# Layer-normalised multi-head cross-attention with output projection, bias and residual

A Trainium2 kernel in raw Bass, and a series of changes to it. Each change is traced through the code, then its result is given.

The kernel handles four batches of 512 tokens with 16 heads of width 16, taken as four units of four heads per batch. A first phase normalises both inputs on the vector engine, transposes and projects on the tensor engine, and splits queries and keys into three bf16 parts that the sync engine writes to DRAM and reloads as stacked rows. A second phase computes row maxima, scores, exponentials on the scalar engine and value products, while gpsimd prepares the negated maxima and the value tiles. A last phase multiplies by the reciprocals of the row sums on gpsimd, applies the output projection on the tensor engine, and adds the input on the vector engine before the stores. The eight PSUM banks are shared by all phases under several names, and only explicit semaphore counts order the engines and the DMAs.

## The inputs

The reference program's inputs, by name, type and shape:

~~~text
x: float32 [4, 512, 256]
ctx_1024: float32 [4, 512, 256]
L0_xattn_ln_q_g: float32 [256]
L0_xattn_ln_q_b: float32 [256]
L0_xattn_ln_k_g: float32 [256]
L0_xattn_ln_k_b: float32 [256]
L0_xattn_ln_v_g: float32 [256]
L0_xattn_ln_v_b: float32 [256]
L0_xattn_w_q: float32 [256, 256]
L0_xattn_w_k: float32 [256, 256]
L0_xattn_w_v: float32 [256, 256]
L0_xattn_w_fc: float32 [256, 256]
L0_xattn_b_fc: float32 [256]
~~~

## The kernel

This version passes the check below.

~~~python
from contextlib import ExitStack
import concourse.bass as bass
from concourse import mybir
F32 = mybir.dt.float32
BF16 = mybir.dt.bfloat16
ALU = mybir.AluOpType
ACT = mybir.ActivationFunctionType
AX = mybir.AxisListType
P = 128
B, S, DM = 4, 512, 256
HEADS, HD = 16, 16
G = 4
UNITS = HEADS // G
T = S // P
FT = DM // P
ROWS = 6 * HD
MROWS = 3
TILES = T * G
QUADS = T * UNITS
TAIL = TILES * UNITS - 20
LEAD = 24
EPS = 1e-5
SCALE = float(HD) ** -0.5
QPARTS = ((0, 0, 3), (3, 1, 2), (5, 2, 1))
DMA = 16
def build(nc, x, ctx_in, wq, wk, wv, wfc, ln_cols, b_fc, eye, out):
    with ExitStack() as stack:
        def sb(name, shape, dt=F32):
            return stack.enter_context(nc.sbuf_tensor(name, shape, dt))
        def sem(name):
            return stack.enter_context(nc.semaphore(name))
        q_rows = nc.dram_tensor("q_rows", (B, 2, 6, HD, HEADS // 2, S), BF16, kind="Internal").ap()
        k_rows = nc.dram_tensor("k_rows", (B, 2, 6, HD, HEADS // 2, S), BF16, kind="Internal").ap()
        unit_out = nc.dram_tensor("unit_out", (B, UNITS, G, 32, S), F32, kind="Internal").ap()
        recip_rows = nc.dram_tensor("recip_rows", (B - 1, HEADS, S), F32, kind="Internal").ap()
        ident = sb("ident", [P, P])
        ident_b = sb("ident_b", [P, P], BF16)
        w_sb = {n: sb("w_" + n, [P, FT, DM]) for n in ("q", "k", "v", "fc")}
        lnc = sb("lnc", [P, 6, FT])
        bias = sb("bias", [P, DM])
        eps = sb("eps", [P, 1])
        warm = sb("warm", [P, 1])
        heat = sb("heat", [P, S], BF16)
        xin = sb("xin", [P, B * T, DM])
        cin = sb("cin", [P, B * T, DM])
        xn = sb("xn", [P, 2, T, DM])
        stats = sb("stats", [P, 2 * T, 6])
        mv = sb("mv", [P, 2 * T, 2])
        std = sb("std", [P, 2 * T])
        newton = sb("newton", [P, 4, 2 * T])
        rstd = sb("rstd", [P, 2 * T])
        lnT = sb("lnT", [P, 3, FT, S])
        parts = sb("parts", [P, 4, 3, S], BF16)
        rest = sb("rest", [P, 2, S])
        v_all = sb("v_all", [P, B * T, DM])
        qs = sb("qs", [P, UNITS, G, S], BF16)
        ks = sb("ks", [P, UNITS, G, S], BF16)
        neg_max = sb("neg_max", [P, 4, G, T])
        m_rest = sb("m_rest", [P, 2, G * T])
        m_parts = sb("m_parts", [P, 2, MROWS, G * T], BF16)
        m_rows = sb("m_rows", [MROWS * G * T, 2, P], BF16)
        v_st = sb("v_st", [P, UNITS, T, G, 32])
        zeros = sb("zeros", [P, T * G * HD])
        probs = sb("probs", [P, 4, G, S])
        o_sb = sb("o_sb", [P, 2, S])
        heads_out = cin[:, :, :].rearrange("p a b -> p (a b)").rearrange("p (h t) -> p h t", h=2)
        sums = sb("sums", [P, B - 1, S // 8])
        recips = sb("recips", [P, B - 1, S // 8])
        r_all = sb("r_all", [P, 2, B * S])
        ctxT = sb("ctxT", [P, 2, 2, S])
        ps = stack.enter_context(nc.psum_tensor("ps", [P, 8, S], F32))
        trn = [ps[:, k] for k in (0, 1, 2, 3)]
        prj = [ps[:, k] for k in (4, 5, 6, 7)]
        vps, vps_last = [ps[:, k] for k in (4, 5)], [ps[:, k] for k in (0, 6)]
        st_ps = [ps[:, k] for k in range(4)]
        mx_ps = [ps[:, 2 + 2 * k:4 + 2 * k] for k in range(2)]
        pv_ps = ps[:, 6]
        fc_ps = [[ps[:, 4], ps[:, 5]], [ps[:, 0], ps[:, 1]]]
        mt_ps = ps[:, 7, 0:P // 2].bitcast(BF16)
        s_x01, s_lx, s_lc, s_cst, s_wq, s_w = (sem("s_x01"), sem("s_lx"), sem("s_lc"), sem("s_cst"), sem("s_wq"),
                                               sem("s_w"))
        s_ib, s_eps = sem("s_ib"), sem("s_eps")
        s_bs, s_mv, s_sd, s_nw, s_xn = sem("s_bs"), sem("s_mv"), sem("s_sd"), sem("s_nw"), sem("s_xn")
        s_tr, s_tev, s_prj, s_vprj, s_vev = sem("s_tr"), sem("s_tev"), sem("s_prj"), sem("s_vprj"), sem("s_vev")
        s_p1, s_rest, s_p2, s_p3, s_xr = sem("s_p1"), sem("s_rest"), sem("s_p2"), sem("s_p3"), sem("s_xr")
        s_pw = [sem(f"s_pw{k}") for k in range(4)]
        s_load = [sem(f"s_load{g}") for g in range(UNITS)]
        s_mrow = [sem(f"s_mrow{g}") for g in range(UNITS)]
        s_ones, s_vones = sem("s_ones"), sem("s_vones")
        s_mx, s_red, s_mstep, s_mp, s_mt, s_mtev = (sem("s_mx"), sem("s_red"), sem("s_mstep"), sem("s_mp"),
                                                    sem("s_mt"), sem("s_mtev"))
        s_st, s_exp, s_vst, s_pv, s_oev = sem("s_st"), sem("s_exp"), sem("s_vst"), sem("s_pv"), sem("s_oev")
        s_ow = [sem(f"s_ow{k}") for k in range(2)]
        s_ds, s_rc, s_rw, s_rr = sem("s_ds"), sem("s_rc"), sem("s_rw"), sem("s_rr")
        s_ct, s_fc, s_fin, s_out = sem("s_ct"), sem("s_fc"), sem("s_fin"), sem("s_out")
        x_t = x.rearrange("b (t p) d -> b p t d", p=P)
        c_t = ctx_in.rearrange("b (t p) d -> b p t d", p=P)
        out_t = out.rearrange("b (t p) d -> b p t d", p=P)
        def score_bank(m, last):
            if last and m >= TAIL:
                return st_ps[m % 4], (2 if m < TAIL + 2 else 4)
            return st_ps[m % 2], 2
        s_zero, s_warm, s_heat = sem("s_zero"), sem("s_warm"), sem("s_heat")
        s_own = {e: sem("s_own_" + e) for e in ("sp", "dve", "pe")}
        def wait_alone(eng, name, semaphore, value):
            eng.wait_ge(semaphore, value)
            eng.sem_inc(s_own[name], 1)
        block = stack.enter_context(nc.Block())
        @block.sync
        def _(sp):
            def load_inputs(b):
                sp.dma_start(xin[:, bass.ts(b, T)], x_t[b]).then_inc(s_lx, DMA)
                sp.dma_start(cin[:, bass.ts(b, T)], c_t[b]).then_inc(s_lc, DMA)
            def write_parts(b, own=range(4)):
                for k in own:
                    wait_alone(sp, "sp", s_p3, 4 * b + k + 1)
                    if k < 2:
                        for row, part, n in QPARTS:
                            dst = q_rows[b, k % 2, row:row + n].rearrange("c d h t -> (d h) c t")
                            src = parts[:, k, part, :].unsqueeze(1).to_broadcast([P, n, S])
                            sp.dma_start(dst, src).then_inc(s_pw[k], DMA)
                    else:
                        for row, n in ((0, 3), (3, 2), (5, 1)):
                            dst = k_rows[b, k % 2, row:row + n].rearrange("c d h t -> (d h) c t")
                            sp.dma_start(dst, parts[:, k, 0:n, :]).then_inc(s_pw[k], DMA)
            def load_stacks(b, g):
                wait_alone(sp, "sp", s_pw[g // 2], 3 * DMA * (b + 1))
                wait_alone(sp, "sp", s_pw[2 + g // 2], 3 * DMA * (b + 1))
                for rows, dst in ((q_rows, qs), (k_rows, ks)):
                    sp.dma_start(dst[0:ROWS, g], rows[b, g // 2, :, :, bass.ts(g % 2, G)].rearrange("c d h t -> (c d) h t"))\
                      .then_inc(s_load[g], DMA)
            def write_max_rows(w, slot, par):
                wait_alone(sp, "sp", s_mtev, w + 1)
                sp.dma_start(qs[ROWS:ROWS + MROWS, slot], m_rows[:, par, :]).then_inc(s_mrow[slot], DMA)
            def store_unit(b, g):
                u = UNITS * b + g
                wait_alone(sp, "sp", s_oev, u + 1)
                sp.dma_start(unit_out[b, g].rearrange("j r t -> (j r) t"), o_sb[:, g % 2, :])\
                  .then_inc(s_ow[g % 2], DMA)
                wait_alone(sp, "sp", s_ow[g % 2], DMA * (2 * b + g // 2 + 1))
                wait_alone(sp, "sp", s_ds, 2 * DMA * u)
                rows = 64 * (g % 2)
                sp.dma_start(heads_out[rows:rows + 64, g // 2, bass.ts(b, S)], unit_out[b, g, :, 0:HD, :])\
                  .then_inc(s_ds, DMA)
                if isinstance(b, int) and b == B - 1:
                    sp.dma_start(r_all[rows:rows + 64, g // 2, bass.ts(b, S)], unit_out[b, g, :, HD:32, :])\
                      .then_inc(s_ds, DMA)
                else:
                    sp.dma_start(sums[32 * g:32 * g + 32, b, :],
                                 unit_out[b, g, :, HD, :].rearrange("j (c w) -> j c w", c=8)).then_inc(s_ds, DMA)
            def spread_recips(b):
                wait_alone(sp, "sp", s_rc, b + 1)
                sp.dma_start(recip_rows[b].rearrange("h (c w) -> (h c) w", c=8), recips[:, b, :])\
                  .then_inc(s_rw, DMA)
                wait_alone(sp, "sp", s_rw, DMA * (b + 1))
                wait_alone(sp, "sp", s_rr, 2 * DMA * b)
                for half in range(2):
                    src = recip_rows[b, bass.ts(half, HEADS // 2), :].unsqueeze(1)\
                        .to_broadcast([HEADS // 2, HD, S])
                    sp.dma_start(r_all[:, half, bass.ts(b, S)], src).then_inc(s_rr, DMA)
            def batch(b, first=False, last=False):
                for g in range(UNITS):
                    if g and not last:
                        wait_alone(sp, "sp", s_st, TILES * (UNITS * b + g))
                        load_stacks(b + 1, g - 1)
                    if g:
                        store_unit(b, g - 1)
                    if not (last and g == UNITS - 1):
                        write_max_rows(UNITS * b + g + 1, (g + 1) % UNITS, (g + 1) % 2)
                    if g == 2 and not first:
                        spread_recips(b - 1)
                if not last:
                    wait_alone(sp, "sp", s_st, TILES * UNITS * (b + 1))
                    load_stacks(b + 1, UNITS - 1)
                store_unit(b, UNITS - 1)
            sp.dma_start(xin[:, 0:2], x_t[0][:, 0:2]).then_inc(s_x01, DMA)
            sp.dma_start(xin[:, 2:T], x_t[0][:, 2:T]).then_inc(s_lx, DMA)
            sp.dma_start(ident[:, :], eye).then_inc(s_cst, DMA)
            sp.dma_start(lnc[:, :, :], ln_cols).then_inc(s_cst, DMA)
            sp.dma_start(w_sb["q"][:, :, :], wq.rearrange("(f p) n -> p f n", p=P)).then_inc(s_wq, DMA)
            sp.dma_start(cin[:, 0:T], c_t[0]).then_inc(s_lc, DMA)
            for n, w in (("k", wk), ("v", wv), ("fc", wfc)):
                sp.dma_start(w_sb[n][:, :, :], w.rearrange("(f p) n -> p f n", p=P)).then_inc(s_w, DMA)
            sp.dma_start(bias[:, :], b_fc.partition_broadcast(P)).then_inc(s_w, DMA)
            with sp.Fori(1, B) as i:
                wait_alone(sp, "sp", s_lx, DMA * i)
                wait_alone(sp, "sp", s_lc, DMA * i)
                load_inputs(i)
            write_parts(0)
            load_stacks(0, 0)
            load_stacks(0, 1)
            with sp.Fori(1, B - 1) as i:
                write_parts(i)
            load_stacks(0, 2)
            write_parts(B - 1, (0, 1))
            write_max_rows(0, 0, 0)
            write_parts(B - 1, (2, 3))
            load_stacks(0, 3)
            batch(0, first=True)
            with sp.Fori(1, B - 1) as b:
                batch(b)
            batch(B - 1, last=True)
            with sp.Fori(0, B) as b:
                for h in range(2):
                    wait_alone(sp, "sp", s_fin, 2 * b + h + 1)
                    sp.dma_start(out_t[b][:, bass.ts(h, 2)], xin[:, bass.ds(b * T + 2 * h, 2)])\
                      .then_inc(s_out, DMA)
            wait_alone(sp, "sp", s_out, DMA * 2 * B)
        @block.gpsimd
        def _(pool):
            nc.gpsimd.memset(ks[ROWS:P, :, :, :], 1.0).then_inc(s_ones, 1)
            pool.wait_ge(s_ones, 1)
            nc.gpsimd.memset(v_st[:, :, :, :, HD:32], 1.0).then_inc(s_vones, 1)
            nc.gpsimd.memset(zeros[:, :], 0.0).then_inc(s_zero, 1)
            pool.wait_ge(s_zero, 1)
            pool.wait_ge(s_w, 4 * DMA)
            def third_parts(b, own):
                for k in own:
                    pool.wait_ge(s_p2, 4 * b + k + 1)
                    nc.gpsimd.tensor_tensor(parts[:, k, 2, :], rest[:, k % 2, :], parts[:, k, 1, :],
                                            ALU.subtract).then_inc(s_p3, 1)
            def add_bias(b):
                pool.wait_ge(s_xn, 2 * b + 1)
                nc.gpsimd.tensor_tensor(xin[:, bass.ts(b, T)], xin[:, bass.ts(b, T)],
                                        bias[:, :].unsqueeze(1).to_broadcast([P, T, DM]), ALU.add)\
                  .then_inc(s_xr, 1)
            def minus_max_parts(b, g, first=False):
                w = UNITS * b + g
                pool.wait_ge(s_red, 2 * T * (w + 1))
                if not (first and g < 2):
                    pool.wait_ge(s_mt, w - 1)
                src = neg_max[:, g, :, :].rearrange("p j t -> p (j t)")
                mp, mr = m_parts[:, g % 2], m_rest[:, :, :]
                nc.gpsimd.tensor_tensor(mp[:, 0, :], src, zeros[:, 0:G * T], ALU.add).then_inc(s_mstep, 1)
                pool.wait_ge(s_mstep, 4 * w + 1)
                nc.gpsimd.tensor_tensor(mr[:, 0, :], src, mp[:, 0, :], ALU.subtract).then_inc(s_mstep, 1)
                pool.wait_ge(s_mstep, 4 * w + 2)
                nc.gpsimd.tensor_tensor(mp[:, 1, :], mr[:, 0, :], zeros[:, 0:G * T], ALU.add).then_inc(s_mstep, 1)
                pool.wait_ge(s_mstep, 4 * w + 3)
                nc.gpsimd.tensor_tensor(mp[:, 2, :], mr[:, 0, :], mp[:, 1, :], ALU.subtract).then_inc(s_mstep, 1)
                pool.wait_ge(s_mstep, 4 * w + 4)
                pool.sem_inc(s_mp, 1)
            def stage_values(b, g, first=False):
                w = UNITS * b + g
                if not first:
                    pool.wait_ge(s_pv, T * (w - UNITS + 1))
                nc.gpsimd.tensor_tensor(
                    v_st[:, g, :, :, 0:HD],
                    v_all[:, bass.ts(b, T), G * HD * g:G * HD * (g + 1)].rearrange("p t (j d) -> p t j d", j=G),
                    zeros[:, :].rearrange("p (t j d) -> p t j d", t=T, j=G), ALU.add).then_inc(s_vst, 1)
            with pool.Fori(0, B - 1) as i:
                third_parts(i, range(4))
                add_bias(i)
            third_parts(B - 1, (0, 1))
            minus_max_parts(0, 0, first=True)
            third_parts(B - 1, (2, 3))
            pool.wait_ge(s_vev, 2 * (B - 1))
            stage_values(0, 0, first=True)
            add_bias(B - 1)
            for g in range(1, UNITS):
                minus_max_parts(0, g, first=True)
                stage_values(0, g, first=True)
            pool.wait_ge(s_vev, 2 * B)
            with pool.Fori(1, B) as b:
                for g in range(UNITS):
                    minus_max_parts(b, g)
                    stage_values(b, g)
            for b in range(B):
                pool.wait_ge(s_ds, 2 * DMA * UNITS * (b + 1))
                if b >= 2:
                    pool.wait_ge(s_fc, 2 * (b - 1))
                for c in range(2):
                    if b < B - 1:
                        pool.wait_ge(s_rr, 2 * DMA * (b + 1))
                    else:
                        pool.wait_ge(s_rc, B + 1 + c)
                    own = slice(b * S + c * S // 2, b * S + (c + 1) * S // 2)
                    nc.gpsimd.tensor_tensor(ctxT[:, b % 2, :, bass.ts(c, S // 2)], heads_out[:, :, own],
                                            r_all[:, :, own], ALU.mult).then_inc(s_ct, 1)
        @block.scalar
        def _(act):
            def sqrt_var(b, which=(0, 1)):
                for n in which:
                    act.wait_ge(s_mv, 2 * b + n + 1)
                    nc.scalar.activation(std[:, bass.ts(n, T)], mv[:, bass.ts(n, T), 1], ACT.Sqrt,
                                         bias=eps[:, 0:1]).then_inc(s_sd, 1)
            def transposed(b, n):
                for f in range(FT):
                    k = FT * min(n, 1) + f
                    act.wait_ge(s_tr, 4 * b + k + 1)
                    nc.scalar.activation(lnT[:, n, f, :], trn[k], ACT.Identity,
                                         scale=lnc[:, 2 * n, f:f + 1], bias=lnc[:, 2 * n + 1, f:f + 1])\
                      .then_inc(s_tev, 1)
            def first_parts(b, own):
                for k in own:
                    act.wait_ge(s_prj, 4 * b + k + 1)
                    act.wait_ge(s_pw[k], 3 * DMA * b)
                    nc.scalar.activation(parts[:, k, 0, :], prj[k], ACT.Identity).then_inc(s_p1, 1)
            def second_parts(b, own):
                for k in own:
                    act.wait_ge(s_rest, 4 * b + k + 1)
                    nc.scalar.activation(parts[:, k, 1, :], rest[:, k % 2, :], ACT.Identity).then_inc(s_p2, 1)
            def values(b, k, vps):
                act.wait_ge(s_vprj, 2 * b + k + 1)
                nc.scalar.activation(v_all[:, bass.ds(b * T + 2 * k, 2)],
                                     vps[k].rearrange("p (t n) -> p t n", t=2), ACT.Identity)\
                  .then_inc(s_vev, 1)
            act.wait_ge(s_eps, 1)
            nc.scalar.activation(warm[:, :], eps[:, :], ACT.Sqrt).then_inc(s_warm, 1)
            sqrt_var(0, (0,))
            act.wait_ge(s_cst, 2 * DMA)
            transposed(0, 0)
            sqrt_var(0, (1,))
            transposed(0, 1)
            transposed(0, 2)
            with act.Fori(0, B - 1) as i:
                first_parts(i, (0, 1))
                second_parts(i, (0, 1))
                sqrt_var(i + 1)
                first_parts(i, (2, 3))
                values(i, 0, vps)
                transposed(i + 1, 0)
                second_parts(i, (2, 3))
                values(i, 1, vps)
                transposed(i + 1, 1)
                transposed(i + 1, 2)
            first_parts(B - 1, (0, 1))
            second_parts(B - 1, (0, 1))
            nc.scalar.activation(warm[:, :], eps[:, :], ACT.Exp).then_inc(s_warm, 1)
            first_parts(B - 1, (2, 3))
            values(B - 1, 0, vps_last)
            def max_rows(b, slot, par):
                act.wait_ge(s_mt, UNITS * b + slot + 1)
                nc.scalar.activation(m_rows[:, par, :], mt_ps[0:MROWS * G * T, :], ACT.Identity)\
                  .then_inc(s_mtev, 1)
            def unit_output(b, g):
                u = UNITS * b + g
                act.wait_ge(s_pv, T * (u + 1))
                act.wait_ge(s_ow[g % 2], DMA * (2 * b + g // 2))
                nc.scalar.activation(o_sb[:, g % 2, :], pv_ps, ACT.Identity).then_inc(s_oev, 1)
            def tiles(b, own, last=False, first=False):
                for m in own:
                    g, s, q = m // TILES, m % TILES, m // G
                    act.wait_ge(s_st, TILES * UNITS * b + m + 1)
                    if s % G == 0:
                        act.wait_ge(s_pv, QUADS * b + max(q - 3, 0 if first or q else -3))
                    nc.scalar.activation(probs[:, q % 4, s % G, :], score_bank(m, last)[0], ACT.Exp, scale=SCALE)\
                      .then_inc(s_exp, 1)
                    if s == 3 and not (m == 3 and first):
                        unit_output(b, g - 1) if g else unit_output(b - 1, UNITS - 1)
                    if s == 11 and not (last and g == UNITS - 1):
                        if g:
                            act.wait_ge(s_mrow[g - 1], DMA * (b + 1))
                        else:
                            act.wait_ge(s_mrow[UNITS - 1], DMA * b)
                        max_rows(b, g + 1, (g + 1) % 2)
            max_rows(0, 0, 0)
            second_parts(B - 1, (2, 3))
            values(B - 1, 1, vps_last)
            tiles(0, range(G), first=True)
            with act.Fori(0, B - 1) as b:
                tiles(b, range(G, TILES * UNITS))
                tiles(b + 1, range(G))
            tiles(B - 1, range(G, TILES * UNITS), last=True)
            unit_output(B - 1, UNITS - 1)
        @block.vector
        def _(dve):
            def statistics(b, n):
                head = isinstance(b, int) and b == 0 and n == 0
                dve.wait_ge(s_x01, DMA) if head else dve.wait_ge((s_lx, s_lc)[n], DMA * (b + 1))
                for t in range(T):
                    if head and t == 2:
                        dve.wait_ge(s_lx, DMA)
                    row = (xin, cin)[n][:, bass.ds(b * T + t, 1), :].rearrange("p a d -> p (a d)")
                    last = nc.vector.bn_stats(stats[:, n * T + t, :], row)
                last.then_inc(s_bs, 1)
                wait_alone(dve, "dve", s_bs, 2 * b + n + 1)
                for t in range(T):
                    last = nc.vector.bn_aggr(mv[:, n * T + t, :], stats[:, n * T + t, :])
                last.then_inc(s_mv, 1)
            def inverse_std(own, done):
                y, y2, vy2, corr = (newton[:, k, own] for k in range(4))
                nc.vector.reciprocal(y, std[:, own]).then_inc(s_nw, 1)
                dve.wait_ge(s_nw, done + 1)
                nc.vector.tensor_tensor(y2, y, y, ALU.mult).then_inc(s_nw, 1)
                dve.wait_ge(s_nw, done + 2)
                nc.vector.scalar_tensor_tensor(out=vy2, in0=mv[:, own, 1], scalar=EPS, in1=y2,
                                               op0=ALU.add, op1=ALU.mult).then_inc(s_nw, 1)
                dve.wait_ge(s_nw, done + 3)
                nc.vector.tensor_scalar(corr, vy2, -0.5, 1.5, ALU.mult, ALU.add).then_inc(s_nw, 1)
                dve.wait_ge(s_nw, done + 4)
                nc.vector.tensor_tensor(rstd[:, own], y, corr, ALU.mult).then_inc(s_nw, 1)
                dve.wait_ge(s_nw, done + 5)
            def normalise(b, n):
                if not isinstance(b, int):
                    dve.wait_ge(s_tr, 4 * b - 2 + 2 * n)
                for t in range(T):
                    k = n * T + t
                    row = (xin, cin)[n][:, bass.ds(b * T + t, 1), :].rearrange("p a d -> p (a d)")
                    last = nc.vector.tensor_scalar(xn[:, n, t, :], row, mv[:, k, 0:1], rstd[:, k:k + 1],
                                                   ALU.subtract, ALU.mult)
                last.then_inc(s_xn, 1)
            def rest_of(b, k):
                dve.wait_ge(s_p1, 4 * b + k + 1)
                dve.wait_ge(s_p3, 4 * b + k - 1 if k > 1 else 4 * b)
                nc.vector.tensor_tensor(rest[:, k % 2, :], prj[k], parts[:, k, 0, :], ALU.subtract)\
                  .then_inc(s_rest, 1)
            def max_pair(b, g, k):
                t, h = k // 2, k % 2
                dve.wait_ge(s_mx, 2 * T * (UNITS * b + g) + k + 1)
                nc.vector.tensor_reduce(neg_max[:, g, 2 * h:2 * h + 2, t], mx_ps[h], AX.X, ALU.max,
                                        negate=True).then_inc(s_red, 1)
            nc.vector.memset(eps[:, :], EPS).then_inc(s_eps, 1)
            nc.vector.memset(heat[:, :], 0.0).then_inc(s_heat, 1)
            for n in range(2):
                statistics(0, n)
                dve.wait_ge(s_sd, n + 1)
                inverse_std(bass.ts(n, T), 5 * n)
                normalise(0, n)
            dve.wait_ge(s_cst, 2 * DMA)
            nc.vector.tensor_copy(ident_b[:, :], ident[:, :]).then_inc(s_ib, 1)
            with dve.Fori(0, B - 1) as i:
                for n in range(2):
                    statistics(i + 1, n)
                rest_of(i, 0)
                rest_of(i, 1)
                dve.wait_ge(s_sd, 2 * i + 4)
                inverse_std(slice(0, 2 * T), 5 * i + 10)
                normalise(i + 1, 0)
                rest_of(i, 2)
                rest_of(i, 3)
                normalise(i + 1, 1)
            rest_of(B - 1, 0)
            rest_of(B - 1, 1)
            for k in range(2 * T):
                max_pair(0, 0, k)
            rest_of(B - 1, 2)
            rest_of(B - 1, 3)
            def recip(b):
                dve.wait_ge(s_ds, 2 * DMA * UNITS * (b + 1))
                nc.vector.reciprocal(recips[:, b, :], sums[:, b, :]).then_inc(s_rc, 1)
            for g in range(1, UNITS):
                for k in range(2 * T):
                    max_pair(0, g, k)
            with dve.Fori(1, B) as b:
                for g in range(UNITS):
                    dve.wait_ge(s_mp, UNITS * b + g - UNITS + 1)
                    for k in range(2 * T):
                        max_pair(b, g, k)
                    if g == 2:
                        recip(b - 1)
            def recip_rows_of(half, own):
                dve.wait_ge(s_ds, 2 * DMA * (UNITS * (B - 1) + 2 * half + 2))
                nc.vector.reciprocal(r_all[:, half, own], r_all[:, half, own]).then_inc(s_rc, 1)
            def add_input(b):
                for h in range(2):
                    dve.wait_ge(s_fc, 2 * b + h + 1)
                    dve.wait_ge(s_xr, b + 1)
                    dst = xin[:, bass.ds(b * T + 2 * h, 2)]
                    nc.vector.tensor_tensor(dst, fc_ps[b % 2][h].rearrange("p (t n) -> p t n", t=2), dst, ALU.add)\
                      .then_inc(s_fin, 1)
            recip_rows_of(0, bass.ts(B - 1, S))
            for b in range(B - 2):
                add_input(b)
            for c in range(2):
                recip_rows_of(1, bass.ts(2 * (B - 1) + c, S // 2))
            for b in (B - 2, B - 1):
                add_input(b)
        @block.tensor
        def _(pe):
            def transposes(b, n):
                pe.wait_ge(s_xn, 2 * b + n + 1)
                if not isinstance(b, int):
                    pe.wait_ge(s_tev, 6 * b - (4, 0)[n])
                for f in range(FT):
                    for t in range(T):
                        last = nc.tensor.transpose(trn[FT * n + f][:, bass.ts(t, P)],
                                                   xn[:, n, t, bass.ts(f, P)], ident[:, :])
                    last.then_inc(s_tr, 1)
            def projection_step(k, f):
                r = nc.tensor.matmul(prj[k], w_sb["qk"[k // 2]][:, f, bass.ts(k % 2, P)], lnT[:, k // 2, f, :],
                                     start=(f == 0), stop=(f == FT - 1))
                if f == FT - 1:
                    r.then_inc(s_prj, 1)
            def projections(b, n):
                pe.wait_ge(s_tev, 6 * b + 2 * n + 2)
                for k in (2 * n, 2 * n + 1):
                    if not isinstance(b, int):
                        if n == 0:
                            pe.wait_ge(s_vev, 2 * b - 1 + k)
                        else:
                            pe.wait_ge(s_rest, 4 * b)
                    for f in range(FT):
                        projection_step(k, f)
            def values_step(k, h, bank):
                for f in range(FT):
                    r = nc.tensor.matmul(bank[:, bass.ts(h, DM)], lnT[:, 2, f, bass.ts(2 * k + h, P)],
                                         w_sb["v"][:, f, :], start=(f == 0), stop=(f == FT - 1))
                if h:
                    r.then_inc(s_vprj, 1)
            def values(b, k):
                pe.wait_ge(s_tev, 6 * b + 6)
                pe.wait_ge(s_rest, 4 * b + k + 1)
                for h in range(2):
                    values_step(k, h, vps[k])
            def max_tile(b, n):
                g, t, j = n // TILES, n % TILES // G, n % G
                b, g = b + g // UNITS, g % UNITS
                if n % TILES == 0:
                    pe.wait_ge(s_load[g], 2 * DMA * (b + 1))
                if j % 2 == 0 and not (isinstance(b, int) and b == 0 and n < 4):
                    pe.wait_ge(s_red, (TILES * UNITS * b + n % (TILES * UNITS)) // 2 - 1 if isinstance(b, int)
                               else TILES * UNITS // 2 * b + n % (TILES * UNITS) // 2 - 1)
                r = nc.tensor.matmul(mx_ps[j // 2][:, j % 2, :], qs[0:ROWS, g, j, bass.ts(t, P)], ks[0:ROWS, g, j, :],
                                     start=True, stop=True)
                if j % 2:
                    r.then_inc(s_mx, 1)
            def max_transpose(b, slot, par):
                w = UNITS * b + slot
                pe.wait_ge(s_mp, w + 1)
                wait_alone(pe, "pe", s_mtev, w)
                nc.tensor.transpose(mt_ps[0:MROWS * G * T, :], m_parts[:, par].rearrange("p c n -> p (c n)"),
                                    ident_b[:, :]).then_inc(s_mt, 1)
            def score_tile(b, m, last=False):
                g, t, j = m // TILES, m % TILES // G, m % G
                if m % TILES == 0:
                    pe.wait_ge(s_mrow[g], DMA * (b + 1))
                bank, back = score_bank(m, last)
                if m > 1:
                    pe.wait_ge(s_exp, TILES * UNITS * b + m + 1 - back)
                elif m == 0:
                    pe.wait_ge(s_exp, TILES * UNITS * b)
                if last and m in (TAIL + 2, TAIL + 3):
                    pe.wait_ge(s_red, TILES * UNITS * B // 2)
                nc.tensor.matmul(bank, ks[0:ROWS + MROWS, g, j, bass.ts(t, P)], qs[0:ROWS + MROWS, g, j, :],
                                 start=True, stop=True).then_inc(s_st, 1)
            def values_product(b, q, half):
                g, t = q // T, q % T
                u = UNITS * b + g
                if half == 0:
                    if t == 0:
                        pe.wait_ge(s_vst, u + 1)
                        pe.wait_ge(s_oev, u)
                    pe.wait_ge(s_exp, TILES * UNITS * b + G * (q + 1))
                own = bass.ts(half, S // 2)
                for j in range(G):
                    last = nc.tensor.matmul(pv_ps[32 * j:32 * j + 32, own], v_st[:, g, t, j, :],
                                            probs[:, q % 4, j, own], start=(t == 0 and half == 0),
                                            stop=(t == T - 1 and half == 1), skip_group_check=True)
                if half:
                    last.then_inc(s_pv, 1)
            def quad(b, q, last=False, first=False):
                score, bound = G * q, TILES * UNITS if last else 2 * TILES * UNITS
                for half in range(2):
                    for j in (2 * half, 2 * half + 1):
                        score_tile(b, score + j, last)
                        if score + j + LEAD < bound:
                            max_tile(b, score + j + LEAD)
                    if half and q % T == T - 2 and not (last and q > QUADS - T):
                        max_transpose(b, q // T + 1, (q // T + 1) % 2)
                    if q:
                        values_product(b, q - 1, half)
                    elif not first:
                        values_product(b - 1, QUADS - 1, half)
            pe.wait_ge(s_heat, 1)
            for k in range(16):
                nc.tensor.matmul(ps[:, 7], heat[:, 0:P], heat[:, :], start=True, stop=True)
            pe.wait_ge(s_cst, 2 * DMA)
            transposes(0, 0)
            for k in range(4):
                nc.tensor.matmul(ps[:, 7], heat[:, 0:P], heat[:, :], start=True, stop=True)
            pe.wait_ge(s_wq, DMA)
            projections(0, 0)
            transposes(0, 1)
            pe.wait_ge(s_w, 4 * DMA)
            with pe.Fori(0, B - 1) as i:
                projections(i, 1)
                values(i, 0)
                transposes(i + 1, 0)
                values(i, 1)
                transposes(i + 1, 1)
                projections(i + 1, 0)
            done = B - 1
            steps = [("k", k, f) for k in (2, 3) for f in range(FT)] + [("v", k, h) for k in range(2) for h in range(2)]
            pe.wait_ge(s_ones, 1)
            pe.wait_ge(s_tev, 6 * done + 6)
            for n in range(LEAD):
                if n == 2:
                    pe.wait_ge(s_rest, 4 * done + 2)
                if n == TILES + 4:
                    pe.wait_ge(s_ib, 1)
                    pe.wait_ge(s_rest, 4 * B)
                    max_transpose(0, 0, 0)
                max_tile(0, n)
                if n % 2 and (2 < n < TILES - 2 or n > TILES + 4):
                    kind, k, part = steps.pop(0)
                    if kind == "k":
                        projection_step(k, part)
                    else:
                        values_step(k, part, vps_last[k])
            pe.wait_ge(s_vev, 2 * B - 1)
            quad(0, 0, first=True)
            pe.wait_ge(s_vev, 2 * B)
            pe.wait_ge(s_vones, 1)
            with pe.Fori(0, B - 1) as b:
                for q in range(1, QUADS):
                    quad(b, q)
                quad(b + 1, 0)
            for q in range(1, QUADS):
                quad(B - 1, q, last=True)
            for half in range(2):
                values_product(B - 1, QUADS - 1, half)
            with pe.Fori(0, B // 2) as i:
                for par in range(2):
                    for t in range(T):
                        if t % 2 == 0:
                            pe.wait_ge(s_ct, 4 * i + 2 * par + t // 2 + 1)
                            if t == 0:
                                pe.wait_ge(s_fin, 4 * i)
                        for half in range(2):
                            last = nc.tensor.matmul(fc_ps[par][t // 2][:, bass.ts(t % 2, DM)],
                                                    ctxT[:, par, half, bass.ts(t, P)], w_sb["fc"][:, half, :],
                                                    start=(half == 0), stop=(half == 1))
                        if t % 2:
                            last.then_inc(s_fc, 1)
def kernel(x, ctx_1024, L0_xattn_ln_q_g, L0_xattn_ln_q_b, L0_xattn_ln_k_g, L0_xattn_ln_k_b, L0_xattn_ln_v_g,
           L0_xattn_ln_v_b, L0_xattn_w_q, L0_xattn_w_k, L0_xattn_w_v, L0_xattn_w_fc, L0_xattn_b_fc):
    import numpy as np
    import concourse.bacc as bacc
    from concourse.bass_utils import run_bass_kernel_spmd
    def by_dimension(w):
        return np.ascontiguousarray(np.asarray(w).T.reshape(DM, 2, HEADS // 2, HD).transpose(0, 1, 3, 2)
                                    .reshape(DM, DM))
    vectors = (L0_xattn_ln_q_g, L0_xattn_ln_q_b, L0_xattn_ln_k_g, L0_xattn_ln_k_b, L0_xattn_ln_v_g, L0_xattn_ln_v_b)
    arrays = {
        "x": np.asarray(x),
        "context": np.asarray(ctx_1024),
        "wqT": by_dimension(L0_xattn_w_q),
        "wkT": by_dimension(L0_xattn_w_k),
        "wvT": np.ascontiguousarray(np.asarray(L0_xattn_w_v).T),
        "wfcT": np.ascontiguousarray(np.asarray(L0_xattn_w_fc).T),
        "ln_cols": np.ascontiguousarray(np.stack([np.asarray(v).reshape(FT, P) for v in vectors]).transpose(2, 0, 1)),
        "b_fc": np.asarray(L0_xattn_b_fc),
        "eye": np.eye(P, dtype=np.float32),
    }
    nc = bacc.Bacc("TRN2", target_bir_lowering=False, num_devices=1)
    args = [nc.dram_tensor(n, a.shape, mybir.dt.from_np(a.dtype), kind="ExternalInput").ap()
            for n, a in arrays.items()]
    out = nc.dram_tensor("out", (B, S, DM), F32, kind="ExternalOutput").ap()
    build(nc, *args, out)
    result = run_bass_kernel_spmd(nc, [arrays], core_ids=[0])
    return result.results[0]["out"]
~~~

## The check

Each version is built for the chip and then run in the instruction-level simulator with its race detector on. The run must end, and the outputs must be finite and agree with the reference within bounds. A version can fail by a data race (a PSUM bank conflict among them), a semaphore race, a deadlock, NaN or inf, wrong values, a read of memory that it has not written, or a refusal by the build. The simulator fills memory that was never written with NaN and refuses most reads of bytes that still belong to an earlier tile.

## Change 1, to the kernel above

~~~diff
--- before.py
+++ after.py
@@ -592,11 +592,13 @@
                     pe.wait_ge(s_rest, 4 * B)
                     max_transpose(0, 0, 0)
                 max_tile(0, n)
-                if n % 2 and (2 < n < TILES - 2 or n > TILES + 4):
+                if n % 2 and (2 < n < TILES - 2 or n in (TILES + 1, TILES + 5)):
                     kind, k, part = steps.pop(0)
                     if kind == "k":
                         projection_step(k, part)
                     else:
+                        if (k, part) == (1, 0):
+                            pe.wait_ge(s_rest, 4 * done + 3)
                         values_step(k, part, vps_last[k])
             pe.wait_ge(s_vev, 2 * B - 1)
             quad(0, 0, first=True)
~~~

This moves the last two value-projection steps to n equal to TILES + 1 and TILES + 5, with a wait on s_rest before the first. Two things are to be checked: whether rest_of(B - 1, 2) has finished reading prj[2] before values_step writes the same bank through vps_last[1], and whether s_rest can reach 4 * done + 3 without tensor-engine work queued behind that wait.

`rest_of(B - 1, 2)` reads `prj[2]`, bank 6, and adds the fifteenth count to `s_rest`: twelve from three batches, then k = 0, 1, 2. `vps_last[1]` is the same `ps[:, 6]`. The odd n from 3 to 13 issue six entries of `steps`, so n = 17 issues `("v", 1, 0)` behind a wait for 4 * 3 + 3 = 15. The Trainium skill ("PSUM — Partial Sum Buffer") states that the vector queue is strict FIFO, so 15 includes that read. The scalar engine's read of bank 6 comes earlier still, through `s_p1`. The last entry leaves at n = 21.

Ahead of `rest_of(B - 1, 2)` the vector engine runs eight `max_pair(0, 0, k)`, which need `s_mx` at 8; `max_tile(0, 15)` supplies the eighth. `s_p1` at 15 needs `projection_step(2, 1)`, issued at n = 5. `s_p3` at 13 needs parts 0 and 1 of the last batch, both projected before this loop. All of that tensor work precedes n = 17, so the wait is met.

Verdict: it passes the check.

Result: the version passed the check.

## Change 2, on top of change 1

~~~diff
--- before.py
+++ after.py
@@ -200,12 +200,16 @@
             with sp.Fori(1, B - 1) as b:
                 batch(b)
             batch(B - 1, last=True)
-            with sp.Fori(0, B) as b:
+            with sp.Fori(0, B - 1) as b:
                 for h in range(2):
-                    wait_alone(sp, "sp", s_fin, 2 * b + h + 1)
+                    wait_alone(sp, "sp", s_fin, T * b + 2 * h + 2)
                     sp.dma_start(out_t[b][:, bass.ts(h, 2)], xin[:, bass.ds(b * T + 2 * h, 2)])\
                       .then_inc(s_out, DMA)
-            wait_alone(sp, "sp", s_out, DMA * 2 * B)
+            for first, n in ((0, 2), (2, 1), (3, 1)):
+                wait_alone(sp, "sp", s_fin, T * (B - 1) + first + n)
+                sp.dma_start(out_t[B - 1][:, first:first + n], xin[:, bass.ds((B - 1) * T + first, n)])\
+                  .then_inc(s_out, DMA)
+            wait_alone(sp, "sp", s_out, DMA * (2 * B + 1))
         @block.gpsimd
         def _(pool):
             nc.gpsimd.memset(ks[ROWS:P, :, :, :], 1.0).then_inc(s_ones, 1)
@@ -266,17 +270,21 @@
                     minus_max_parts(b, g)
                     stage_values(b, g)
             for b in range(B):
+                pool.wait_ge(s_ds, 2 * DMA * (UNITS * b + 2))
+                if b >= 2:
+                    pool.wait_ge(s_fc, T * (b - 1))
+                if b < B - 1:
+                    pool.wait_ge(s_rr, 2 * DMA * (b + 1))
+                else:
+                    pool.wait_ge(s_rc, B)
+                nc.gpsimd.tensor_tensor(ctxT[:, b % 2, 0, :], heads_out[:, 0, bass.ts(b, S)],
+                                        r_all[:, 0, bass.ts(b, S)], ALU.mult).then_inc(s_ct, 1)
                 pool.wait_ge(s_ds, 2 * DMA * UNITS * (b + 1))
-                if b >= 2:
-                    pool.wait_ge(s_fc, 2 * (b - 1))
-                for c in range(2):
-                    if b < B - 1:
-                        pool.wait_ge(s_rr, 2 * DMA * (b + 1))
-                    else:
-                        pool.wait_ge(s_rc, B + 1 + c)
-                    own = slice(b * S + c * S // 2, b * S + (c + 1) * S // 2)
-                    nc.gpsimd.tensor_tensor(ctxT[:, b % 2, :, bass.ts(c, S // 2)], heads_out[:, :, own],
-                                            r_all[:, :, own], ALU.mult).then_inc(s_ct, 1)
+                for t in range(T):
+                    if b == B - 1:
+                        pool.wait_ge(s_rc, B + 1 + t)
+                    nc.gpsimd.tensor_tensor(ctxT[:, b % 2, 1, bass.ts(t, P)], heads_out[:, 1, bass.ts(b * T + t, P)],
+                                            r_all[:, 1, bass.ts(b * T + t, P)], ALU.mult).then_inc(s_ct, 1)
         @block.scalar
         def _(act):
             def sqrt_var(b, which=(0, 1)):
@@ -312,9 +320,9 @@
             transposed(0, 0)
             sqrt_var(0, (1,))
             transposed(0, 1)
+            first_parts(0, (0, 1))
             transposed(0, 2)
             with act.Fori(0, B - 1) as i:
-                first_parts(i, (0, 1))
                 second_parts(i, (0, 1))
                 sqrt_var(i + 1)
                 first_parts(i, (2, 3))
@@ -323,8 +331,8 @@
                 second_parts(i, (2, 3))
                 values(i, 1, vps)
                 transposed(i + 1, 1)
+                first_parts(i + 1, (0, 1))
                 transposed(i + 1, 2)
-            first_parts(B - 1, (0, 1))
             second_parts(B - 1, (0, 1))
             nc.scalar.activation(warm[:, :], eps[:, :], ACT.Exp).then_inc(s_warm, 1)
             first_parts(B - 1, (2, 3))
@@ -453,17 +461,17 @@
                 dve.wait_ge(s_ds, 2 * DMA * (UNITS * (B - 1) + 2 * half + 2))
                 nc.vector.reciprocal(r_all[:, half, own], r_all[:, half, own]).then_inc(s_rc, 1)
             def add_input(b):
-                for h in range(2):
-                    dve.wait_ge(s_fc, 2 * b + h + 1)
-                    dve.wait_ge(s_xr, b + 1)
-                    dst = xin[:, bass.ds(b * T + 2 * h, 2)]
-                    nc.vector.tensor_tensor(dst, fc_ps[b % 2][h].rearrange("p (t n) -> p t n", t=2), dst, ALU.add)\
+                dve.wait_ge(s_xr, b + 1)
+                for t in range(T):
+                    dve.wait_ge(s_fc, T * b + t + 1)
+                    dst = xin[:, b * T + t, :]
+                    nc.vector.tensor_tensor(dst, fc_ps[b % 2][t // 2][:, bass.ts(t % 2, DM)], dst, ALU.add)\
                       .then_inc(s_fin, 1)
             recip_rows_of(0, bass.ts(B - 1, S))
             for b in range(B - 2):
                 add_input(b)
-            for c in range(2):
-                recip_rows_of(1, bass.ts(2 * (B - 1) + c, S // 2))
+            for t in range(T):
+                recip_rows_of(1, bass.ts((B - 1) * T + t, P))
             for b in (B - 2, B - 1):
                 add_input(b)
         @block.tensor
@@ -592,7 +600,7 @@
                     pe.wait_ge(s_rest, 4 * B)
                     max_transpose(0, 0, 0)
                 max_tile(0, n)
-                if n % 2 and (2 < n < TILES - 2 or n in (TILES + 1, TILES + 5)):
+                if n % 2 and (n < TILES - 4 or n in (TILES + 1, TILES + 5)):
                     kind, k, part = steps.pop(0)
                     if kind == "k":
                         projection_step(k, part)
@@ -615,16 +623,14 @@
             with pe.Fori(0, B // 2) as i:
                 for par in range(2):
                     for t in range(T):
-                        if t % 2 == 0:
-                            pe.wait_ge(s_ct, 4 * i + 2 * par + t // 2 + 1)
-                            if t == 0:
-                                pe.wait_ge(s_fin, 4 * i)
+                        pe.wait_ge(s_ct, (T + 1) * (2 * i + par) + t + 2)
+                        if t == 0:
+                            pe.wait_ge(s_fin, T * (par + 1) * i)
                         for half in range(2):
                             last = nc.tensor.matmul(fc_ps[par][t // 2][:, bass.ts(t % 2, DM)],
                                                     ctxT[:, par, half, bass.ts(t, P)], w_sb["fc"][:, half, :],
                                                     start=(half == 0), stop=(half == 1))
-                        if t % 2:
-                            last.then_inc(s_fc, 1)
+                        last.then_inc(s_fc, 1)
 def kernel(x, ctx_1024, L0_xattn_ln_q_g, L0_xattn_ln_q_b, L0_xattn_ln_k_g, L0_xattn_ln_k_b, L0_xattn_ln_v_g,
            L0_xattn_ln_v_b, L0_xattn_w_q, L0_xattn_w_k, L0_xattn_w_v, L0_xattn_w_fc, L0_xattn_b_fc):
     import numpy as np
~~~

This makes the output tail work per token tile, moves first_parts(…, (0, 1)) before transposed(…, 2), and starts the interleaved projection steps at n equal to 1. Two things are to be checked: whether add_input's read of one half of an fc_ps bank is kept apart from the matmul into its other half, and whether prj[2] is free when projection_step writes it at n equal to 1.

`fc_ps[0][0]` is bank 4, and tiles t = 0 and t = 1 of batch 0 write its columns 0 to 255 and 256 to 511. The tensor engine now adds to `s_fc` after every tile. `add_input(0)` at t = 0 waits for `s_fc` at 1 and reads the first half. Meanwhile the tensor engine needs only `s_ct` at 3 to start t = 1 in the same bank; its `s_fin` wait stands at t == 0 alone and asks for 0. Nothing orders the two. The Trainium skill ("PSUM — Partial Sum Buffer") states that two engines on one bank and quadrant collide even when their columns differ. Both use partitions 0 to 127, so this is a race on bank 4.

At n = 1 `projection_step(2, 0)` writes `prj[2]`, bank 6. Before the loop the tensor engine waits for `s_tev` at 24, the end of `transposed(3, 2)`. On the in-order scalar queue that follows `second_parts(2, (2, 3))`, which waited for `s_rest` at 12, so bank 6 is free. The collision in bank 4 remains.

Verdict: it fails with a data race.

Result: the version failed with a data race.

~~~text
PsumBankConflict: PSUM bank conflict (core 0): DVE READ(ps) and the earlier PE WRITE(ps) both use PSUM bank 4, partitions 0-31, and nothing orders them: the earlier instruction is PE instruction #1192 and engine DVE is only synchronized with PE instructions through #1190. Two engines may not access one 2048-byte PSUM bank within the same 32-partition quadrant at the same time, reads included and whether or not their bytes overlap (here partitions 0-127 on PE and 0-127 on DVE): the bank is one single-ported RAM per partition and the hardware does not arbitrate. On trn2 the NEFF runs to completion and NRT reports TRAINIUM_NC_ERROR_TYPE_PSUM_COLLISION (NRT_EXEC_COMPLETED_WITH_ERR, code 1004), a colliding read can return corrupted data and a colliding Activation or DVE write is mostly dropped; measured for every pairing of a PE write, an Activation read or write and a DVE read or write in one block, clean across quadrants and across banks. Order the two with a semaphore wait, or put them on different banks. (neuron-cc's scheduler fences such pairs, in a pass concourse does not run; Tile serializes the accesses to each PSUM bank.)
[cut]
~~~

## Change 3, on top of change 1

~~~diff
--- before.py
+++ after.py
@@ -75,7 +75,7 @@
         st_ps = [ps[:, k] for k in range(4)]
         mx_ps = [ps[:, 2 + 2 * k:4 + 2 * k] for k in range(2)]
         pv_ps = ps[:, 6]
-        fc_ps = [[ps[:, 4], ps[:, 5]], [ps[:, 0], ps[:, 1]]]
+        fc_ps = [[ps[:, k, 0:DM] for k in own] for own in ((4, 5, 2, 3), (0, 1, 7, 6))]
         mt_ps = ps[:, 7, 0:P // 2].bitcast(BF16)
         s_x01, s_lx, s_lc, s_cst, s_wq, s_w = (sem("s_x01"), sem("s_lx"), sem("s_lc"), sem("s_cst"), sem("s_wq"),
                                                sem("s_w"))
@@ -266,17 +266,21 @@
                     minus_max_parts(b, g)
                     stage_values(b, g)
             for b in range(B):
+                pool.wait_ge(s_ds, 2 * DMA * (UNITS * b + 2))
+                if b >= 2:
+                    pool.wait_ge(s_fc, T * (b - 1))
+                if b < B - 1:
+                    pool.wait_ge(s_rr, 2 * DMA * (b + 1))
+                else:
+                    pool.wait_ge(s_rc, B)
+                nc.gpsimd.tensor_tensor(ctxT[:, b % 2, 0, :], heads_out[:, 0, bass.ts(b, S)],
+                                        r_all[:, 0, bass.ts(b, S)], ALU.mult).then_inc(s_ct, 1)
                 pool.wait_ge(s_ds, 2 * DMA * UNITS * (b + 1))
-                if b >= 2:
-                    pool.wait_ge(s_fc, 2 * (b - 1))
-                for c in range(2):
-                    if b < B - 1:
-                        pool.wait_ge(s_rr, 2 * DMA * (b + 1))
-                    else:
-                        pool.wait_ge(s_rc, B + 1 + c)
-                    own = slice(b * S + c * S // 2, b * S + (c + 1) * S // 2)
-                    nc.gpsimd.tensor_tensor(ctxT[:, b % 2, :, bass.ts(c, S // 2)], heads_out[:, :, own],
-                                            r_all[:, :, own], ALU.mult).then_inc(s_ct, 1)
+                for t in range(T):
+                    if b == B - 1:
+                        pool.wait_ge(s_rc, B + 1 + t)
+                    nc.gpsimd.tensor_tensor(ctxT[:, b % 2, 1, bass.ts(t, P)], heads_out[:, 1, bass.ts(b * T + t, P)],
+                                            r_all[:, 1, bass.ts(b * T + t, P)], ALU.mult).then_inc(s_ct, 1)
         @block.scalar
         def _(act):
             def sqrt_var(b, which=(0, 1)):
@@ -312,9 +316,9 @@
             transposed(0, 0)
             sqrt_var(0, (1,))
             transposed(0, 1)
+            first_parts(0, (0, 1))
             transposed(0, 2)
             with act.Fori(0, B - 1) as i:
-                first_parts(i, (0, 1))
                 second_parts(i, (0, 1))
                 sqrt_var(i + 1)
                 first_parts(i, (2, 3))
@@ -323,8 +327,8 @@
                 second_parts(i, (2, 3))
                 values(i, 1, vps)
                 transposed(i + 1, 1)
+                first_parts(i + 1, (0, 1))
                 transposed(i + 1, 2)
-            first_parts(B - 1, (0, 1))
             second_parts(B - 1, (0, 1))
             nc.scalar.activation(warm[:, :], eps[:, :], ACT.Exp).then_inc(s_warm, 1)
             first_parts(B - 1, (2, 3))
@@ -453,17 +457,17 @@
                 dve.wait_ge(s_ds, 2 * DMA * (UNITS * (B - 1) + 2 * half + 2))
                 nc.vector.reciprocal(r_all[:, half, own], r_all[:, half, own]).then_inc(s_rc, 1)
             def add_input(b):
-                for h in range(2):
-                    dve.wait_ge(s_fc, 2 * b + h + 1)
-                    dve.wait_ge(s_xr, b + 1)
-                    dst = xin[:, bass.ds(b * T + 2 * h, 2)]
-                    nc.vector.tensor_tensor(dst, fc_ps[b % 2][h].rearrange("p (t n) -> p t n", t=2), dst, ALU.add)\
+                dve.wait_ge(s_xr, b + 1)
+                for t in range(T):
+                    dve.wait_ge(s_fc, T * b + t + 1)
+                    dst = xin[:, b * T + t, :]
+                    nc.vector.tensor_tensor(dst, fc_ps[b % 2][t], dst, ALU.add)\
                       .then_inc(s_fin, 1)
             recip_rows_of(0, bass.ts(B - 1, S))
             for b in range(B - 2):
                 add_input(b)
-            for c in range(2):
-                recip_rows_of(1, bass.ts(2 * (B - 1) + c, S // 2))
+            for t in range(T):
+                recip_rows_of(1, bass.ts((B - 1) * T + t, P))
             for b in (B - 2, B - 1):
                 add_input(b)
         @block.tensor
@@ -592,7 +596,7 @@
                     pe.wait_ge(s_rest, 4 * B)
                     max_transpose(0, 0, 0)
                 max_tile(0, n)
-                if n % 2 and (2 < n < TILES - 2 or n in (TILES + 1, TILES + 5)):
+                if n % 2 and (n < TILES - 4 or n in (TILES + 1, TILES + 5)):
                     kind, k, part = steps.pop(0)
                     if kind == "k":
                         projection_step(k, part)
@@ -615,16 +619,16 @@
             with pe.Fori(0, B // 2) as i:
                 for par in range(2):
                     for t in range(T):
-                        if t % 2 == 0:
-                            pe.wait_ge(s_ct, 4 * i + 2 * par + t // 2 + 1)
-                            if t == 0:
-                                pe.wait_ge(s_fin, 4 * i)
+                        if par and t == T - 1:
+                            pe.wait_ge(s_oev, B * UNITS)
+                        pe.wait_ge(s_ct, (T + 1) * (2 * i + par) + t + 2)
+                        if t == 0:
+                            pe.wait_ge(s_fin, T * (par + 1) * i)
                         for half in range(2):
-                            last = nc.tensor.matmul(fc_ps[par][t // 2][:, bass.ts(t % 2, DM)],
+                            last = nc.tensor.matmul(fc_ps[par][t],
                                                     ctxT[:, par, half, bass.ts(t, P)], w_sb["fc"][:, half, :],
                                                     start=(half == 0), stop=(half == 1))
-                        if t % 2:
-                            last.then_inc(s_fc, 1)
+                        last.then_inc(s_fc, 1)
 def kernel(x, ctx_1024, L0_xattn_ln_q_g, L0_xattn_ln_q_b, L0_xattn_ln_k_g, L0_xattn_ln_k_b, L0_xattn_ln_v_g,
            L0_xattn_ln_v_b, L0_xattn_w_q, L0_xattn_w_k, L0_xattn_w_v, L0_xattn_w_fc, L0_xattn_b_fc):
     import numpy as np
~~~

This gives each output tile its own fc_ps bank, makes the division and input addition per tile, and shifts first_parts and the projection steps earlier. Two things are to be checked: whether the earlier readers of banks 2, 3, 6 and 7 have finished before the output projection writes them, and whether the sync engine's s_fin thresholds cover both xin tiles that each output DMA reads.

`score_tile` at m = 46 waits for `s_red` at 128, which is every `max_pair` read of banks 2 to 5. The final `values_product` waits for `s_exp` at 256, every exponential; these include the score reads of banks 2 and 3, and the last of them follow the final `max_rows` read of bank 7 on the in-order scalar queue. Bank 6 is `fc_ps[1][3]`, written only after `pe.wait_ge(s_oev, B * UNITS)`. The banks are free.

`add_input` now adds one to `s_fin` per token tile, four per batch. The sync loop still calls `wait_alone(sp, "sp", s_fin, 2 * b + h + 1)` and then stores two tiles, `xin[:, bass.ds(b * T + 2 * h, 2)]`. At b = 0, h = 0 the threshold is 1, which the add into tile 0 supplies. The add into tile 1 waits for `s_fc` at 2 and gives the second count. No other line holds the DMA back, so it can read tile 1 of `xin` before or during that write. At h = 1 the threshold is 2, while tiles 2 and 3 finish at counts 3 and 4. The stored rows can lack the projection.

Verdict: it fails with a data race.

Result: the version failed with a data race.

~~~text
RaceCondition: Single-core race (core 0)
READ(xin) without proper synchronization with prior op WRITE(xin) which is DVE instruction #274, but this READ is only synchronized with DVE instructions through #273. The current op is SDMA packets on HWDGE queue of SP (qSPDynamicHW) engines 0,1,2,3,4,5,6,7,8,9,10,11,12,13,14,15 (#169 on engine 0).
Prior Instruction I-2095 : DVE TensorTensor wait:S[s_fc]>=2 out=[dt.float32@xin_set+256:[[4096, 128], [1, 256]]] in=[dt.float32@ps_set+2560:[[4096, 128], [1, 256]], dt.float32@xin_set+256:[[4096, 128], [1, 256]]] op=AluOpType.add  update:S[s_fin]++1
[cut]
~~~

## Change 4, on top of change 1

~~~diff
--- before.py
+++ after.py
@@ -592,7 +592,7 @@
                     pe.wait_ge(s_rest, 4 * B)
                     max_transpose(0, 0, 0)
                 max_tile(0, n)
-                if n % 2 and (2 < n < TILES - 2 or n in (TILES + 1, TILES + 5)):
+                if n % 2 and (2 < n < TILES - 2 or n > TILES + 4):
                     kind, k, part = steps.pop(0)
                     if kind == "k":
                         projection_step(k, part)
~~~

This puts the last two value-projection steps back at the odd n above TILES + 4, keeping the added wait on s_rest. Two things are to be checked: whether the selected values of n still issue exactly the eight entries of steps, and whether the read of prj[2] by rest_of(B - 1, 2) is ordered before values_step writes vps_last[1].

The odd n with 2 < n < 14 are 3, 5, 7, 9, 11 and 13, and those above TILES + 4 = 20 and below LEAD = 24 are 21 and 23. That makes eight values. `steps` holds four "k" entries and four "v" entries, and each selected n pops one. `("v", 1, 0)` leaves at 21 and `("v", 1, 1)` at 23, which brings `s_vprj` to the 8 that `values(B - 1, 1, vps_last)` waits for.

`rest_of(B - 1, 2)` gives the fifteenth `s_rest` count and `rest_of(B - 1, 3)` the sixteenth, in order on the vector queue. At n = 20 the tensor engine waits for `4 * B` = 16, so the read of `prj[2]` is over before `values_step` writes bank 6 at n = 21. The kept wait for 4 * 3 + 3 = 15 is already met there. The count 16 needs `s_mx` at 8 from `max_tile(0, 15)`, `s_p1` at 16 after `projection_step(3, 1)` at n = 9, and `s_p3` at 14 from parts 0 and 1. None of these lies behind n = 20.

Verdict: it passes the check.

Result: the version passed the check.
